# A change to a kernel

A Trainium2 kernel in raw Bass. Each change is traced through the code before it is run; then its result is given, and at the end why.

## The inputs

From the reference program:

~~~python
kernel_name = 'mk_gnn_preln_d4_gnn_r16_f25bb6'
~~~

The reference program's inputs, by name, type and shape:

~~~text
x: float32 [6250, 128]
src: int32 [200000]
dst: int32 [200000]
edge_type_9: int32 [200000]
edge_weight1: float32 [200000, 1]
L1_gnn_W: float32 [256, 128]
L1_gnn_b: float32 [128]
L2_gnn_W_msg: float32 [128, 128]
L2_gnn_b_msg: float32 [128]
L2_gnn_edge_embed: float32 [9, 128]
L2_gnn_W_ih: float32 [384, 128]
L2_gnn_W_hh: float32 [384, 128]
L2_gnn_b_ih: float32 [384]
L2_gnn_b_hh: float32 [384]
L3_gnn_weight: float32 [128, 128]
L3_gnn_att: float32 [1, 4, 64]
~~~

## The kernel

This version passes the check below. Parts that the changes do not touch are left out, as marked.

~~~python
from contextlib import ExitStack
import concourse.bass as bass
from concourse import mybir
from concourse.alu_op_type import AluOpType as ALU
ACT = mybir.ActivationFunctionType
F32 = mybir.dt.float32
BF16 = mybir.dt.bfloat16
I32 = mybir.dt.int32
AX = mybir.AxisListType.X
DVE_ENGINE = mybir.EngineType.DVE
def ceil_div(a, b):
    return -(-a // b)
def build(nc, x, src, dst, edge_type, edge_weight, mean_w, mean_b, msg_w, msg_b, embed, w_ih, w_hh,
          b_ih, b_hh, att_w, att, out):
    P = 128
    NODES, D = x.shape
    (EDGES,) = src.shape
    BLOCKS = ceil_div(NODES, P)
    LAST = NODES - (BLOCKS - 1) * P
    NPAD = BLOCKS * P
    CHUNKS = ceil_div(EDGES, P)
    EPAD = CHUNKS * P
    TAIL = EPAD - EDGES
    RING = 16
    HALF = RING // 2
    ITERS = ceil_div(CHUNKS + BLOCKS - 1, RING)
    STEPS = ITERS * RING
    CT = ceil_div(CHUNKS, P)
    CREST = CHUNKS - (CT - 1) * P
    KT = ceil_div(STEPS, P)
    KW = KT * P
    TYPES = embed.shape[0]
    ROW = D + TYPES
    NOBODY = 1 << 20
    EPS = 1e-5
    HEADS = att.shape[1]
    C = att.shape[2] // 2
    HA = 2 * HEADS
    ROW3 = D + HA
    BIG = 1.0e38
    IT3 = 37
    COLS3 = 2 * RING
    ONEHOT_COLS = IT3 * COLS3
    GATHER_COLS = CHUNKS - ONEHOT_COLS
    QUARTER = 3
    RING3 = 4 * QUARTER
    ROUNDS3 = ceil_div(GATHER_COLS, RING3)
    TAIL3 = GATHER_COLS - (ROUNDS3 - 1) * RING3
    LATE3 = 4
    G3 = 4
    GROUPS3 = COLS3 // G3
    LOWS = 2 * P
    HIGHS = ceil_div(BLOCKS, 2)
    HM = HEADS * HIGHS
    LNG = 6
    NLN = ceil_div(BLOCKS, LNG)
    COPIES = 8
    MROW = D + 1
    Q = 4
    GROUPS = STEPS // Q
    PIECE = LNG // 2
    PIECES = ceil_div(BLOCKS, PIECE)
    OUTSIDE = 200.0
    QW = 256
    NQ = ceil_div(NPAD, QW)
    NATT = ceil_div(BLOCKS, 3)
    FINAL = 7
    FB = BLOCKS // FINAL
    WL = 16 * (11 + 2 * HEADS)
    assert D == P and BLOCKS % FINAL == 0 and KT == CT and LATE3 + ROUNDS3 <= IT3 and TAIL3 > 0
    ctx = ExitStack()
    with ctx:
        def sb(name, shape, dt=F32):
            return ctx.enter_context(nc.sbuf_tensor(name, shape, dt))
        def sem(name):
            return ctx.enter_context(nc.semaphore(name))
        def dram(name, shape, dt=F32):
            return nc.dram_tensor(name, shape, dt).ap()
        dst_pad = dram("dst_pad", (EPAD,), I32)
        src_pad = dram("src_pad", (EPAD,), I32)
        type_pad = dram("type_pad", (EPAD,), I32)
        weight_pad = dram("weight_pad", (EPAD,), F32)
        tables = [dram(f"table{n}", (NPAD, D)) for n in range(2)]
        edge_rows = dram("edge_rows", (KW, 3, P), BF16)
# ... lines 85 to 89 left out
        X = sb("X", [P, BLOCKS, D])
# ... lines 91 to 94 left out
        H = sb("H", [P, BLOCKS, D])
# ... lines 96 to 108 left out
        ones = sb("ones", [P, P])
        pad_i = sb("pad_i", [1, TAIL], I32)
        pad_z = sb("pad_z", [1, TAIL], I32)
        pad_f = sb("pad_f", [1, TAIL], F32)
        first_dst = sb("first_dst", [P, CT], I32)
        prev_dst = sb("prev_dst", [P, CT], I32)
# ... lines 115 to 147 left out
        before = sb("before", [P, BLOCKS])
# ... lines 149 to 172 left out
        PS = ctx.enter_context(nc.psum_tensor("PS", [P, 8, 512], F32))
        consts_set = sem("consts_set")
        copied = sem("copied")
        x_loaded = sem("x_loaded")
        ends_loaded = sem("ends_loaded")
        w_loaded = sem("w_loaded")
        dve_done = sem("dve_done")
# ... lines 180 to 253 left out
        gathered3 = [sem(f"gathered3_{q}") for q in range(4)]
        ring_cleared = sem("ring_cleared")
        src3_loaded = sem("src3_loaded")
        low_made = sem("low_made")
        low_turned = sem("low_turned")
# ... lines 259 to 267 left out
        multiplied3 = sem("multiplied3")
        picked_logits = sem("picked_logits")
        all_logits = sem("all_logits")
        ends_turn = sem("ends_turn")
# ... lines 272 to 283 left out
        HWv = acc[:, 0:BLOCKS * ROW3].rearrange("p (b r) -> p b r", r=ROW3)
        al = hT[:, 0:CHUNKS * HEADS]
        al3 = al.rearrange("p (j h) -> p j h", h=HEADS)
        aj = H[:, :, :].rearrange("p b f -> p (b f)")[:, 0:CHUNKS * HEADS]
        aj3 = aj.rearrange("p (j h) -> p j h", h=HEADS)
        mx = msg[:, 0:CHUNKS * HEADS]
        mx3 = mx.rearrange("p (j h) -> p j h", h=HEADS)
        flat_ring = ring[:, :, :].rearrange("p a b -> p (a b)")
        flat_hot = onehot[:, :, :].rearrange("p a b -> p (a b)")
        dst3 = flat_ring[:, 0:CHUNKS].bitcast(I32)
        prev3 = flat_hot[:, 0:CHUNKS].bitcast(I32)
        not_start = w_step[:, 0:CHUNKS]
        start_low = dst_rel[:, 0:CHUNKS]
        src3 = src_idx[:, 0:CHUNKS]
        AN = CHUNKS * HEADS
        raw3 = flat_ring[:, 0:KW].bitcast(I32)
        low_i = flat_hot[:, 0:KW].bitcast(I32)
        lowT = flat_hot[:, 0:KW // 2].bitcast(BF16)
        B3 = 2 * G3
        taken = [0]
        def part_of_msg(columns):
            taken[0] += columns
            return msg[:, taken[0] - columns:taken[0]]
# ... lines 307 to 310 left out
        lows = type_step[0:1, 0:B3 * P].bitcast(BF16).rearrange("p (n s e) -> p n s e", n=2, e=P)
        parts3 = part_of_msg(3 * HM).bitcast(BF16).rearrange("p (a v m) -> p a v m", a=3, v=2)
        left3 = products[:, 0, 0:2, :]
        spread_bank = (0, 1, 6, 7)
        ones_row = flat_ring[0:1, KW:KW + P // 2].bitcast(BF16)
        dstT = onehot[:, 0:2 * Q, :]
        same = onehot[:, 2 * Q:4 * Q, :]
        picked = flat_ring[:, 0:2 * Q * MROW].rearrange("p (s r) -> p s r", r=MROW)
        sums_out = flat_ring[:, 2 * Q * MROW:(2 * Q + COPIES) * MROW].rearrange("p (s r) -> p s r", r=MROW)
        in_block = type_step
        acc_m = acc[:, 0:BLOCKS * MROW].rearrange("p (b r) -> p b r", r=MROW)
        pieces = [msg[:, n * COPIES * PIECE * MROW:(n + 1) * COPIES * PIECE * MROW] for n in range(2)]
        meanT = onehot[:, :, :].rearrange("p a b -> p (a b)")[:, 0:2 * LNG * P].rearrange("p (n k) -> p n k", n=2)
        rows3_bf = hT[:, 0:3 * KW // 2].bitcast(BF16).rearrange("p (a k) -> p a k", a=3)
        src_high = hT[:, 3 * KW // 2:5 * KW // 2].bitcast(I32)
        src_low = hT[:, 5 * KW // 2:7 * KW // 2].bitcast(I32)
        marks = big[:, 0:CT * P].bitcast(BF16).rearrange("p (t k) -> p t k", k=2 * P)
        ones_bf = big[:, CT * P:CT * P + P // 2].bitcast(BF16)
        rows = [acc[:, n * KW:(n + 1) * KW] for n in range(3)] + [hT[:, 0:KW]]
        rows_i = [r.bitcast(I32) for r in rows]
        acc_d = acc[:, 0:NPAD]
        h_flat = H[:, :, :].rearrange("p b f -> p (b f)")
        def slot(u, w):
            return PS[:, u // 2, (u % 2) * 256:(u % 2) * 256 + w]
        block = ctx.enter_context(nc.Block())
        @block.sync
        def _(sp):
            sp.wait_ge(consts_set, 1)
            for n, (full, pad, tail) in enumerate(((dst_pad, dst, pad_i), (src_pad, src, pad_z), (type_pad, edge_type, pad_z),
                                                   (weight_pad, edge_weight, pad_f))):
                sp.dma_start(full[0:EDGES].rearrange("(a b) -> a b", a=16), pad.rearrange("(a b) -> a b", a=16)
                             ).then_inc(copied, 16)
                sp.dma_start(full[EDGES:EPAD].rearrange("(a b) -> a b", a=1), tail[:, :]).then_inc(copied, 16)
                if n == 0:
                    sp.wait_ge(ring_cleared, 1)
                    sp.dma_start(raw3[0:P - 1, 0:CHUNKS], src[0:(P - 1) * CHUNKS].rearrange("(p j) -> p j", p=P - 1)
                                 ).then_inc(src3_loaded, 16)
                    sp.dma_start(raw3[P - 1:P, 0:CHUNKS - TAIL], src[(P - 1) * CHUNKS:EDGES].rearrange("(p j) -> p j", p=1)
                                 ).then_inc(src3_loaded, 16)
            whole = (BLOCKS - 1) * P
            sp.dma_start(X[:, 0:BLOCKS - 1, :], x[0:whole, :].rearrange("(b p) f -> p b f", p=P)).then_inc(x_loaded, 16)
            sp.dma_start(X[0:LAST, BLOCKS - 1, :], x[whole:NODES, :]).then_inc(x_loaded, 16)
            sp.dma_start(w_mean[:, :, :], mean_w.rearrange("(a f) o -> f a o", a=2)).then_inc(w_loaded, 16)
            sp.dma_start(b_mean[:, :], mean_b.rearrange("(a o) -> a o", a=1).broadcast_to([P, D])
                         ).then_inc(w_loaded, 16)
            sp.dma_start(w3[:, 0:D], att_w).then_inc(w_loaded, 16)
            sp.dma_start(emb[:, :], embed).then_inc(w_loaded, 16)
            sp.dma_start(emb_b[:, :], msg_b.rearrange("(a o) -> a o", a=1).broadcast_to([TYPES, D])).then_inc(w_loaded, 16)
            with nc.allow_non_contiguous_dma("a few columns of biases"):
                sp.dma_start(bcol[:, 0:3], b_ih.rearrange("(g j) -> j g", g=3)).then_inc(w_loaded, 16)
                sp.dma_start(bcol[:, 3:6], b_hh.rearrange("(g j) -> j g", g=3)).then_inc(w_loaded, 16)
                for h in range(HEADS):
                    sp.dma_start(att_cols[h * C:(h + 1) * C, h:h + 1], att[0, h:h + 1, 0:C].rearrange("a c -> c a")
                                 ).then_inc(w_loaded, 16)
                    sp.dma_start(att_cols[h * C:(h + 1) * C, HEADS + h:HEADS + h + 1],
                                 att[0, h:h + 1, C:2 * C].rearrange("a c -> c a")).then_inc(w_loaded, 16)
            def write_table(n, norm, groups):
                for g in groups:
                    sp.wait_ge(ln_relu, NLN * norm + g + 1)
                    b0, b1 = g * LNG, min(BLOCKS, (g + 1) * LNG)
                    sp.dma_start(tables[n][b0 * P:b1 * P, :].rearrange("(b p) f -> p b f", p=P),
                                 H[:, b0:b1, :]).then_inc(table_written, 16)
            sp.wait_ge(low_ready, 1)
            sp.dma_start(low_rows.rearrange("(t p) e -> p t e", p=P), lowT.rearrange("p (t e) -> p t e", e=P)
                         ).then_inc(low_stored, 16)
            write_table(0, 0, range(NLN))
# ... lines 377 to 395 left out
            def load_rows3(i, q):
                sp.dma_start(rows3[:, q * Q:(q + 1) * Q, :],
                             edge_rows[bass.ds(i * RING + q * Q, Q), :, :].rearrange("k a e -> a k e")
                             ).then_inc(rows3_loaded[q], 16)
            for q in range(RING // Q):
                load_rows3(0, q)
            with sp.Fori(0, ITERS - 1) as i:
                for q in range(RING // Q):
                    sp.wait_ge(spread, i * (RING // Q) + (q + 1))
# ... lines 405 to 407 left out
            AHEAD = 6
# ... lines 409 to 415 left out
                                 ).then_inc(pieces_loaded[c % 2], 16)
                if c >= AHEAD and c % 2 == 0:
                    write_table(1, 2, [(c - AHEAD) // 2])
            write_table(1, 2, range((PIECES - 1 - AHEAD) // 2 + 1, NLN))
            sp.wait_ge(added, 2 * STEPS)
            sp.wait_ge(summed, 2 * STEPS)
            sp.wait_ge(staged, 2 * ITERS * 2)
            sp.dma_start(dst3, dst_pad.rearrange("(p j) -> p j", p=P)).then_inc(last_loaded, 16)
            sp.dma_start(prev3[1:P, :], dst_pad[CHUNKS - 1:EPAD - 1].rearrange("(p j) -> p j", p=P - 1)
                         ).then_inc(last_loaded, 16)
            sp.dma_start(prev3[0:1, 1:CHUNKS], dst_pad[0:CHUNKS - 1].rearrange("(p j) -> p j", p=1)
                         ).then_inc(last_loaded, 16)
            with nc.allow_non_contiguous_dma("the first destination of each row"):
                sp.dma_start(first3[:, :], dst_pad.rearrange("(p j) -> p j", p=P)[:, 0:1]).then_inc(last_loaded, 16)
            sp.dma_start(src3[:, 0:CHUNKS], src_pad.rearrange("(p j) -> p j", p=P)).then_inc(last_loaded, 16)
            sp.wait_ge(att_stored, NATT)
            sp.dma_start(logit_table.rearrange("(b p) h -> p b h", p=P), HWv[:, :, D:ROW3]).then_inc(logits_written, 16)
            def load_lows(i, m):
                sp.dma_start(lows[:, m % 2, :, :], low_rows[bass.ds(i * COLS3 + m * 2 * G3, 2 * G3), :].unsqueeze(0)
                             ).then_inc(lows_loaded[m % 2], 16)
            def low_round(i, first):
                for m in range(first, COLS3 // (2 * G3)):
                    sp.wait_ge(low_spread, i * GROUPS3 + 2 * (m - 1))
                    load_lows(i, m)
            for m in range(2):
                load_lows(0, m)
            low_round(0, 2)
            with sp.Fori(1, IT3) as i:
                low_round(i, 0)
            sp.wait_ge(starts_written, 16 * BLOCKS)
            sp.dma_start(aj, start_logits.rearrange("(p j) h -> p (j h)", p=P)).then_inc(filled_back, 16)
            sp.wait_ge(sums_ready, 1)
            sp.dma_start(sums_dram.rearrange("(p j) h -> p (j h)", p=P), mx).then_inc(sums_written, 16)
            for n in range(FINAL):
                sp.wait_ge(out_ready, n + 1)
                b0, b1 = n * FB, min(BLOCKS - 1, (n + 1) * FB)
                sp.dma_start(out[b0 * P:b1 * P, :].rearrange("(b p) f -> p b f", p=P), X[:, b0:b1, :]).then_inc(out_written, 16)
            sp.dma_start(out[whole:NODES, :], X[0:LAST, BLOCKS - 1, :]).then_inc(out_written, 16)
            sp.wait_ge(out_written, 16 * (FINAL + 1))
        @block.gpsimd
        def _(pool):
            pool.memset(pad_i[:, :], NOBODY)
            pool.memset(pad_z[:, :], 0)
            pool.memset(att_cols[:, :], 0.0)
            pool.memset(X[:, BLOCKS - 1, :], 0.0)
            pool.memset(pad_f[:, :], 0.0).then_inc(consts_set, 1)
            pool.iota(iota_k[:, :], pattern=[[1, KW]], base=0, channel_multiplier=0,
                      allow_small_or_imprecise_dtypes=True)
            pool.iota(pidx[:, :], pattern=[[0, 1]], base=0, channel_multiplier=1, allow_small_or_imprecise_dtypes=True)
            pool.iota(kcol[:, :], pattern=[[P, KT]], base=0, channel_multiplier=1,
                      allow_small_or_imprecise_dtypes=True).then_inc(consts_set, 1)
            pool.memset(first_dst[:, :], 0)
            pool.memset(prev_dst[:, :], -P).then_inc(consts_set, 1)
            pool.wait_ge(consts_set, 3)
            with nc.allow_non_contiguous_dma("one number of each chunk"):
                for full, at, off in ((first_dst, 0, 0), (prev_dst, 1, P - 1)):
                    body, tail = P * P, (CT - 1) * P * P
                    pool.dma_start(full[at:P, 0:1], dst[off:off + (P - at) * P].rearrange("(p e) -> p e", e=P)[:, 0:1]
                                   ).then_inc(ends_loaded, 16)
                    lead = off - at * P
                    pool.dma_start(full[:, 1:CT - 1], dst[body + lead:tail + lead].rearrange("(t p e) -> p t e", p=P, e=P)[:, :, 0]
                                   ).then_inc(ends_loaded, 16)
                    pool.dma_start(full[0:CREST - 1, CT - 1:CT],
                                   dst[tail + lead:tail + lead + (CREST - 1) * P].rearrange("(p e) -> p e", e=P)[:, 0:1]
                                   ).then_inc(ends_loaded, 16)
                    z = tail + lead + (CREST - 1) * P
                    pool.dma_start(full[CREST - 1:CREST, CT - 1:CT], dst[z:z + 1].rearrange("(p e) -> p e", p=1)
                                   ).then_inc(ends_loaded, 16)
            pool.wait_ge(copied, 128)
            pool.wait_ge(chunks_known, 1)
            def gather_rows(n, pad):
                view = pad.rearrange("(c e) -> c e", e=P)
                dest = rows[n] if n == 3 else rows_i[n]
                for t in range(KT):
                    pool.indirect_dma_start(dest[:, t * P:(t + 1) * P], None, view,
                                            bass.IndirectOffsetOnAxis(ap=chunk_idx[:, t:t + 1], axis=0)
                                            ).then_inc(rows_gathered[n], 16)
            for n, pad in enumerate((dst_pad, src_pad, type_pad)):
                gather_rows(n, pad)
            def edge_gathers(turn):
                pool.wait_ge(table_written, 16 * NLN * (turn + 1))
                with pool.Fori(0, ITERS) as i:
                    for h in range(2):
                        pool.wait_ge(staged, i * 2 + (2 * ITERS * turn + h + 1))
                        pool.sem_inc(pool_passed, 1)
                        for u in range(h * HALF, (h + 1) * HALF):
                            pool.indirect_dma_start(ring[:, u, 0:D], None, tables[turn],
                                                    bass.IndirectOffsetOnAxis(ap=idx_stage[:, u:u + 1], axis=0)
                                                    ).then_inc(gathered[u], 16)
            edge_gathers(0)
            pool.wait_ge(rows_parted, 48)
            gather_rows(3, weight_pad)
            pool.wait_ge(backs_zeroed, 32 * COPIES)
            def scatter(q):
                for s in range(Q):
                    u = q * Q + s
                    pool.indirect_dma_start(back[u % COPIES], bass.IndirectOffsetOnAxis(ap=idx_stage[:, u:u + 1], axis=0),
                                            sums_out[:, u % COPIES, :], None, compute_op=ALU.add
                                            ).then_inc(scattered[u % COPIES], 16)
            with pool.Fori(0, ITERS) as i:
                for q in range(RING // Q):
                    pool.wait_ge(sums_taken, i * (RING // Q) + (q + 1))
# ... lines 518 to 523 left out
            for b in range(BLOCKS):
                pool.indirect_dma_start(start_logits, bass.IndirectOffsetOnAxis(ap=begin_i[:, b:b + 1], axis=0),
                                        HWv[:, b, D + HEADS:ROW3], None, bounds_check=EPAD - 1, oob_is_err=False
                                        ).then_inc(starts_written, 16)
            pool.wait_ge(logits_written, 16)
# ... lines 529 to 531 left out
            def gather_round(i, columns):
                for q in range(ceil_div(columns, QUARTER)):
                    pool.wait_ge(staged3, i * 4 + (q + 1))
                    pool.sem_inc(pool_passed, 1)
                    for u in range(q * QUARTER, min(columns, (q + 1) * QUARTER)):
                        pool.indirect_dma_start(stage3[:, u, :], None, logit_table,
                                                bass.IndirectOffsetOnAxis(ap=idx_stage[:, u:u + 1], axis=0)
                                                ).then_inc(gathered3[q], 16)
            with pool.Fori(0, ROUNDS3 - 1) as i:
                gather_round(i, RING3)
            gather_round(ROUNDS3 - 1, TAIL3)
            pool.wait_ge(sums_written, 16)
            for b in range(BLOCKS):
                pool.indirect_dma_start(sumsN[:, b, :], None, sums_dram,
                                        bass.IndirectOffsetOnAxis(ap=end_i[:, b:b + 1], axis=0),
                                        bounds_check=EPAD - 1, oob_is_err=False).then_inc(sums_back[b // FB], 16)
        @block.scalar
        def _(act):
            def deviations(n, g):
                b0, b1 = g * LNG, min(BLOCKS, (g + 1) * LNG)
                act.wait_ge(ln_var, NLN * n + g + 1)
                act.activation(sd[:, b0:b1], ve[:, b0:b1], ACT.Sqrt).then_inc(ln_sd, 1)
            def normalize(n, g):
                act.wait_ge(ln_scale, NLN * n + g + 1)
                if g == 0 and n in (1, 3):
                    act.wait_ge(table_written, 16 * NLN * (1 if n == 1 else 2))
                for b in range(g * LNG, min(BLOCKS, (g + 1) * LNG)):
                    ins = act.activation(H[:, b, :], X[:, b, :], ACT.Relu, bias=nmr[:, b:b + 1], scale=rstd[:, b:b + 1])
                ins.then_inc(ln_relu, 1)
            def layer_norm(n):
                deviations(n, 0)
                for g in range(NLN):
                    if g < NLN - 1:
                        deviations(n, g + 1)
                    normalize(n, g)
            def store_h(n):
                for q in range(ceil_div(BLOCKS, 4)):
                    w = min(4, BLOCKS - 4 * q) * P
                    act.wait_ge(h_turned, ceil_div(BLOCKS, 4) * (n - 1) + q + 1)
                    act.activation(hT[:, q * 512:q * 512 + w], PS[:, q % 8, 0:w], ACT.Copy).then_inc(h_stored, 1)
            def edge_stages(turn):
                def stage(i, h):
                    act.activation(idx_stage[:, h * HALF:(h + 1) * HALF], src_idx[:, bass.ds(i * RING + h * HALF, HALF)],
                                   ACT.Copy).then_inc(staged, 1)
                for h in range(2):
                    stage(0, h)
                with act.Fori(0, ITERS - 1) as i:
                    for h in range(2):
                        act.wait_ge(summed, i * RING + (STEPS * turn + (h + 1) * HALF))
                        stage(i + 1, h)
# ... lines 582 to 586 left out
            def turned_out(n, dest, want):
                act.wait_ge(rows_turned, want)
                base = 4 * (n % 2)
                flat = PS[:, base:base + 4, :].rearrange("p a b -> p (a b)")
                act.activation(dest[:, 0:KW], flat[:, 0:KW], ACT.Copy).then_inc(rows_stored, 1)
# ... lines 592 to 603 left out
            GI = RING // Q
            def weigh(i, q):
                act.wait_ge(rows_picked, i * GI + (q + 1))
                for s in range(Q):
                    act.activation(picked[:, (q % 2) * Q + s, 0:D], PS[:, 2 + q % 2, s * P:(s + 1) * P], ACT.Copy,
                                   scale=w_step[:, bass.ds(i * RING + (q * Q + s), 1)])
                act.activation(picked[:, (q % 2) * Q:(q % 2 + 1) * Q, D], in_block[:, bass.ds(i * RING + q * Q, Q)], ACT.Copy
                               ).then_inc(rows_weighted, 1)
            def take(i, q):
                act.wait_ge(equals_summed, i * GI + (q + 1))
                act.wait_ge(places_ready, i * GI + (q + 1))
                for s in range(0, Q, 2):
                    u = q * Q + s
                    for v in (u, u + 1):
                        if not (isinstance(i, int) and i == 0 and v < COPIES):
                            act.wait_ge(scattered[v % COPIES], i * 32 + 16 * (v // COPIES))
                    bank = 4 + 2 * (q % 2) + s // 2
                    ins = act.activation(sums_out[:, u % COPIES:u % COPIES + 2, :],
                                         PS[:, bank, :].rearrange("p (s r) -> p s r", s=2)[:, :, 0:MROW], ACT.Copy)
                ins.then_inc(sums_taken, 1)
            def back_round(i, first):
                for q in range(GI):
                    weigh(i, q)
                    if q or not first:
                        take(i if q else i - 1, (q - 1) % GI)
            back_round(0, True)
            with act.Fori(1, ITERS) as i:
                back_round(i, False)
            take(ITERS - 1, GI - 1)
            store_h(1)
# ... lines 634 to 677 left out
            def quarter(i, q):
                if isinstance(i, int) and i >= ROUNDS3 - 1:
                    return min(QUARTER, max(0, TAIL3 - q * QUARTER)) if i == ROUNDS3 - 1 else 0
                return QUARTER
            def stage3_in(i, q):
                k = quarter(i, q)
                if k:
                    act.activation(idx_stage[:, q * QUARTER:q * QUARTER + k],
                                   src3[:, bass.ds(i * RING3 + (ONEHOT_COLS + q * QUARTER), k)], ACT.Copy).then_inc(staged3, 1)
            def stage3_out(i, q):
                k = quarter(i, q)
                if k:
                    act.wait_ge(gathered3[q], i * (16 * QUARTER) + 16 * k)
                    act.activation(al3[:, bass.ds(i * RING3 + (ONEHOT_COLS + q * QUARTER), k), :],
                                   stage3[:, q * QUARTER:q * QUARTER + k, 0:HEADS], ACT.Copy).then_inc(all_logits, 1)
            def low_hots3(i, g):
                n = i * GROUPS3 + g
                act.wait_ge(low_spread, n + 1)
                if not (isinstance(i, int) and i == 0 and g < 4):
                    act.wait_ge(low_hot[1], n - 3)
                act.activation(apart[:, g % 4, :], PS[:, spread_bank[g % 4], :], ACT.Abs, bias=minus_p[:, 0:1]
                               ).then_inc(low_apart, 1)
                act.wait_ge(low_apart, n + 1)
                if not (isinstance(i, int) and i == 0 and g < 4):
                    act.wait_ge(picked3, n - 3)
                act.activation(low_hots[0][:, g % 4, :], apart[:, g % 4, :], ACT.Relu, bias=1.0, scale=-1.0
                               ).then_inc(low_hot[0], 1)
            def logit_round(i, gathers):
                for q in range(4):
                    for g in range(q * GROUPS3 // 4, (q + 1) * GROUPS3 // 4):
                        low_hots3(i, g)
                    if gathers:
                        r = i - LATE3
                        stage3_out(r, q)
                        if quarter(r + 1 if isinstance(r, int) else r, q):
                            act.wait_ge(all_logits, r * 4 + (q + 1))
                            stage3_in(r + 1, q)
            for q in range(4):
                stage3_in(0, q)
            logit_round(0, False)
            with act.Fori(1, LATE3) as i:
                logit_round(i, False)
            with act.Fori(LATE3, LATE3 + ROUNDS3 - 2) as i:
# ... lines 721 to 730 left out
        def _(pe):
            pe.wait_ge(adv_ready, 1)
            pe.matmul(PS[:, 0, 0:CT], tri[:, :], adv[:, :], start=True, stop=False)
            pe.matmul(PS[:, 0, 0:CT], ones[:, :], adv_sum[:, :], start=False, stop=True).then_inc(adv_summed, 1)
            pe.wait_ge(low_made, 1)
            for t in range(KT):
# ... lines 737 to 753 left out
            def turn_rows(n):
                if n < 3:
                    pe.wait_ge(rows_ready[n], 1)
                else:
                    pe.wait_ge(rows_gathered[3], 16 * KT)
                if n >= 2:
                    pe.wait_ge(rows_stored, n - 1)
                for t in range(KT):
                    ins = pe.transpose(PS[:, 4 * (n % 2) + t // 4, (t % 4) * P:(t % 4 + 1) * P], rows[n][:, t * P:(t + 1) * P],
                                       ident[:, :])
                ins.then_inc(rows_turned, 1)
# ... lines 765 to 767 left out
            def turn_h(n):
                for q in range(ceil_div(BLOCKS, 4)):
                    if q >= 8:
                        pe.wait_ge(h_stored, ceil_div(BLOCKS, 4) * (n - 1) + q - 7)
                    k = min(4, BLOCKS - 4 * q)
                    pe.wait_ge(ln_relu, NLN * n + (4 * q + k - 1) // LNG + 1)
                    for j in range(k):
                        ins = pe.transpose(PS[:, q % 8, j * P:(j + 1) * P], H[:, 4 * q + j, :], ident[:, :])
                    ins.then_inc(h_turned, 1)
                pe.wait_ge(h_stored, ceil_div(BLOCKS, 4) * n)
# ... lines 778 to 801 left out
            GI = RING // Q
            def spread_group(i, q):
                pe.wait_ge(rows3_loaded[q], i * 16 + 16)
                if not (isinstance(i, int) and i == 0 and q == 0):
                    pe.wait_ge(same_raw, i * GI + q)
                r3 = rows3[:, q * Q:(q + 1) * Q, :].rearrange("a s e -> a (s e)")
                pe.matmul(PS[:, 0, :], pick[:, 0, :], r3, start=True, stop=True)
                pe.matmul(PS[:, 1, :], pick[:, 1, :], r3, start=True, stop=True).then_inc(spread, 1)
            def pick_rows(i, q, at):
                pe.wait_ge(picks_ready, i * GI + (q + 1))
                for s in range(Q):
                    ins = pe.matmul(PS[:, 2 + q % 2, s * P:(s + 1) * P], dstT[:, (q % 2) * Q + s, :],
                                    h_flat[:, bass.ds(at[q * Q + s], D)], start=True, stop=True)
                ins.then_inc(rows_picked, 1)
            def sum_equals(i, q):
                pe.wait_ge(rows_weighted, i * GI + (q + 1))
                pe.wait_ge(same_ready, i * GI + (q + 1))
                if not (isinstance(i, int) and i == 0 and q < 2):
                    pe.wait_ge(sums_taken, i * GI + (q - 1))
                for s in range(Q):
                    ins = pe.matmul(PS[:, 4 + 2 * (q % 2) + s // 2, (s % 2) * 256:(s % 2) * 256 + MROW],
                                    same[:, (q % 2) * Q + s, :], picked[:, (q % 2) * Q + s, :], start=True, stop=True)
                ins.then_inc(equals_summed, 1)
            def back_round(i, first, last):
                _, at = nc.values_load_multi_w_load_instructions(
                    off_row[0:1, bass.ds(i * RING, RING)], engines=[mybir.EngineType.PE], min_val=0,
                    max_val=(BLOCKS - 1) * D,
                    skip_runtime_bounds_check_because="the blocks are clamped where the offsets are made")
                for q in range(GI):
                    if q or not first:
                        sum_equals(i if q else i - 1, (q - 1) % GI)
                    if q < GI - 1 or not last:
                        spread_group(i if q < GI - 1 else i + 1, (q + 1) % GI)
                    pick_rows(i, q, at)
# ... lines 836 to 849 left out
            def turn_means(g):
                pe.wait_ge(mean_ready, g + 1)
                if g >= 2:
                    pe.wait_ge(mean_stored, g - 1)
                for j, b in enumerate(range(g * LNG, min(BLOCKS, (g + 1) * LNG))):
                    ins = pe.transpose(PS[:, 2 * (g % 2) + j // 4, (j % 4) * P:(j % 4 + 1) * P], acc_m[:, b, 0:D], ident[:, :])
                ins.then_inc(mean_turned, 1)
            def through_weights(g):
                pe.wait_ge(mean_stored, g + 1)
                if g >= 2:
                    pe.wait_ge(mean_added, g - 1)
                for j, b in enumerate(range(g * LNG, min(BLOCKS, (g + 1) * LNG))):
                    to = PS[:, 4 + 2 * (g % 2) + j // 4, (j % 4) * P:(j % 4 + 1) * P]
                    pe.matmul(to, hT[:, b * P:(b + 1) * P], w_mean[:, 0, :], start=True, stop=False)
                    ins = pe.matmul(to, meanT[:, g % 2, j * P:(j + 1) * P], w_mean[:, 1, :], start=False, stop=True)
                ins.then_inc(mean_summed, 1)
# ... lines 866 to 887 left out
            def turn_gru(q):
                k = min(QW, NPAD - QW * q) // P
                pe.wait_ge(gru_ready, q + 1)
                if q >= 2:
                    pe.wait_ge(gru_added, q - 1)
                for j in range(k):
                    ins = pe.transpose(PS[:, q % 2, j * P:(j + 1) * P], gate[:, q % 2, 3, j * P:(j + 1) * P], ident[:, :])
                ins.then_inc(gru_turned, 1)
# ... lines 896 to 922 left out
            def spread_low(i, g):
                pe.wait_ge(lows_loaded[(g // 2) % 2], i * (16 * GROUPS3 // 4) + 16 * (g // 4 + 1))
                if not (isinstance(i, int) and i == 0 and g < 4):
                    pe.wait_ge(low_apart, i * GROUPS3 + (g - 3))
                pe.matmul(PS[:, spread_bank[g % 4], :], ones_row,
                          lows[:, (g // 2) % 2, (g % 2) * G3:(g % 2 + 1) * G3, :].rearrange("p s e -> p (s e)"),
                          start=True, stop=True).then_inc(low_spread, 1)
            def pick_logits(i, g):
                for v in range(2):
                    pe.wait_ge(low_hot[v], i * GROUPS3 + (g + 1))
                if not (isinstance(i, int) and i == 0 and g < 4):
                    pe.wait_ge(multiplied3, i * (GROUPS3 // 2) + (g // 2 - 1))
                for s in range(G3):
                    for v in range(2):
                        for a in range(3):
                            ins = pe.matmul(PS[:, 2 + g % 4, s * P:s * P + HM], low_hots[v][:, g % 4, s * P:(s + 1) * P],
                                            parts3[:, a, v, :], start=(v == 0 and a == 0), stop=(v == 1 and a == 2))
                ins.then_inc(picked3, 1)
            AHEAD3 = 3
            def pick_round(i, last):
                for g in range(GROUPS3):
                    if g + AHEAD3 < GROUPS3 or not last:
                        spread_low(i, g + AHEAD3)
                    pick_logits(i, g)
# ... lines 947 to 963 left out
        def _(dve):
            steps_of_dve = [0]
            def link(ins):
                steps_of_dve[0] += 1
                ins.then_inc(dve_done, 1)
                dve.wait_ge(dve_done, steps_of_dve[0])
            dve.wait_ge(consts_set, 2)
            dve.memset(flat_ring[:, 0:KW], 0.0).then_inc(ring_cleared, 1)
            dve.memset(ones[:, :], 1.0)
            dve.tensor_scalar(minus_p[:, :], pidx[:, :], -1.0, None, ALU.mult)
# ... lines 974 to 977 left out
            link(dve.tensor_scalar(pad_start[:, :], pidx[:, :], float(CREST), 1.0e6, ALU.is_ge, ALU.mult))
            dve.wait_ge(ends_loaded, 128)
            dve.tensor_scalar(dump[:, :], pidx[:, :], float(NPAD), None, ALU.add)
            dve.tensor_scalar(pick[:, 0, :], ones[0:3, :], pidx[0:3, 0:1], 2.0, ALU.mult, ALU.is_equal)
# ... lines 982 to 993 left out
            for t in range(CT):
                dve.memset(vw_before[:, t, 0:1], float(t))
            dve.wait_ge(src3_loaded, 32)
            link(dve.tensor_scalar(low_i, raw3, LOWS - 1, None, ALU.bitwise_and))
            dve.tensor_copy(flat_ring[:, 0:KW], low_i).then_inc(low_made, 1)
# ... lines 999 to 1016 left out
            def moments(n, g):
                b0, b1 = g * LNG, min(BLOCKS, (g + 1) * LNG)
                for b in range(b0, b1):
                    ins = dve.bn_stats(stats[:, b, :], X[:, b, :])
                link(ins)
                for b in range(b0, b1):
                    ins = dve.bn_aggr(mv[:, b, :], stats[:, b, :])
                link(ins)
                if g == 0 and n:
                    dve.wait_ge(ln_relu, NLN * n)
                dve.tensor_scalar(ve[:, b0:b1], mv[:, b0:b1, 1], EPS, None, ALU.add).then_inc(ln_var, 1)
            def scales(n, g):
                b0, b1 = g * LNG, min(BLOCKS, (g + 1) * LNG)
                dve.wait_ge(ln_sd, NLN * n + g + 1)
                link(dve.reciprocal(rstd[:, b0:b1], sd[:, b0:b1]))
                dve.scalar_tensor_tensor(out=nmr[:, b0:b1], in0=mv[:, b0:b1, 0], scalar=-1.0,
                                         in1=rstd[:, b0:b1], op0=ALU.mult, op1=ALU.mult).then_inc(ln_scale, 1)
            def layer_norm(n, update=None):
                for g in range(NLN):
                    if update:
                        link(update(slice(g * LNG, min(BLOCKS, (g + 1) * LNG))))
                    moments(n, g)
                    if g:
                        scales(n, g - 1)
                scales(n, NLN - 1)
# ... lines 1042 to 1058 left out
            def edge_adds(turn):
                width = (ROW, D)[turn]
                def hots(i, h):
                    k = bass.ds(i * RING + h * HALF, HALF)
                    us = slice(h * HALF, (h + 1) * HALF)
                    lane = iota_k[:, 0:P].unsqueeze(1).broadcast_to([P, HALF, P])
                    rel = dst_rel[:, k].unsqueeze(2).broadcast_to([P, HALF, P])
                    ins = dve.tensor_tensor(onehot[:, us, :], lane, rel, ALU.is_equal)
                    if turn == 0:
                        kinds = iota_k[:, 0:TYPES].unsqueeze(1).broadcast_to([P, HALF, TYPES])
                        kind = type_step[:, k].unsqueeze(2).broadcast_to([P, HALF, TYPES])
                        ins = dve.tensor_tensor(ring[:, us, D:ROW], kinds, kind, ALU.is_equal)
                    ins.then_inc(hot_ready, 1)
                def adds(i, h, at):
                    for s in range(HALF):
                        u = h * HALF + s
                        if u % 2 == 0:
                            dve.wait_ge(summed, i * RING + (STEPS * turn + u + 2))
                        dve.wait_ge(added, i * RING + (STEPS * turn + u))
                        a = acc[:, bass.ds(at[u], width)]
                        dve.tensor_tensor(a, a, slot(u, width), ALU.add).then_inc(added, 1)
                def body(i, more):
                    _, at = nc.values_load_multi_w_load_instructions(
                        off_row[0:1, bass.ds(i * RING, RING)], engines=[DVE_ENGINE], min_val=0,
                        max_val=(BLOCKS - 1) * width,
                        skip_runtime_bounds_check_because="the blocks are clamped where the offsets are made")
                    hots(i, 1)
                    adds(i, 0, at)
                    if more:
                        hots(i + 1, 0)
                    adds(i, 1, at)
                hots(0, 0)
                with dve.Fori(0, ITERS - 1) as i:
                    body(i, True)
                body(ITERS - 1, False)
                dve.wait_ge(added, STEPS * (turn + 1))
            dve.wait_ge(rows_stored, 3)
# ... lines 1096 to 1104 left out
            GI = RING // Q
# ... lines 1106 to 1133 left out
            for q in range(GI):
                mark(0, q)
            with dve.Fori(1, ITERS) as i:
                for q in range(GI):
                    mark(i, q)
# ... lines 1139 to 1158 left out
            def add_means(g):
                b0, b1 = g * LNG, min(BLOCKS, (g + 1) * LNG)
                dve.wait_ge(mean_summed, g + 1)
                xs = X[:, b0:b1, :].rearrange("p b f -> p (b f)")
                dve.tensor_tensor(xs, xs, PS[:, 4 + 2 * (g % 2):6 + 2 * (g % 2), :].rearrange("p a b -> p (a b)")[:, 0:(b1 - b0) * P],
                                  ALU.add).then_inc(mean_added, 1)
                dve.wait_ge(mean_added, g + 1)
                moments(2, g)
# ... lines 1167 to 1195 left out
            def gru_add(q):
                k = min(QW, NPAD - QW * q) // P
                dve.wait_ge(gru_turned, q + 1)
                dve.tensor_tensor(X[:, 2 * q:2 * q + k, :].rearrange("p b f -> p (b f)"),
                                  X[:, 2 * q:2 * q + k, :].rearrange("p b f -> p (b f)"), PS[:, q % 2, 0:k * P], ALU.add
                                  ).then_inc(gru_added, 1)
# ... lines 1202 to 1233 left out
            def low_hots_second(i, g):
                dve.wait_ge(low_apart, i * GROUPS3 + (g + 1))
                if not (isinstance(i, int) and i == 0 and g < 4):
                    dve.wait_ge(picked3, i * GROUPS3 + (g - 3))
                dve.tensor_scalar(low_hots[1][:, g % 4, :], apart[:, g % 4, :], float(P), None, ALU.is_equal
                                  ).then_inc(low_hot[1], 1)
            def high_hots3(i, m):
                dve.tensor_tensor(highs[:, m % 2, :, :], iota_k[:, 0:HIGHS].unsqueeze(1).broadcast_to([P, B3, HIGHS]),
                                  src3[:, bass.ds(i * COLS3 + m * B3, B3)].unsqueeze(2).broadcast_to([P, B3, HIGHS]),
                                  ALU.is_equal).then_inc(high_hot, 1)
            def take_logits(i, last):
                M3 = GROUPS3 // 2
                for m in range(M3):
                    more = m < M3 - 1 or not last
                    if more:
                        low_hots_second(i, 2 * m + 2)
                        low_hots_second(i, 2 * m + 3)
                    dve.wait_ge(high_hot, i * M3 + (m + 1))
                    dve.wait_ge(picked3, i * GROUPS3 + (2 * m + 2))
                    dve.tensor_tensor(
                        products[:, m % 2, :, :].rearrange("p s (h b) -> p s h b", h=HEADS),
                        PS[:, 2 + 2 * (m % 2):4 + 2 * (m % 2), :].rearrange("p c (s m) -> p (c s) m", m=P)[:, :, 0:HM].rearrange(
                            "p s (h b) -> p s h b", h=HEADS),
                        highs[:, m % 2, :, :].unsqueeze(2).broadcast_to([P, B3, HEADS, HIGHS]),
                        ALU.mult).then_inc(multiplied3, 1)
                    if more:
                        high_hots3(i, m + 1)
                    dve.wait_ge(multiplied3, i * M3 + (m + 1))
                    dve.tensor_reduce(al3[:, bass.ds(i * COLS3 + m * B3, B3), :],
                                      products[:, m % 2, :, :].rearrange("p s (h b) -> p s h b", h=HEADS), AX, ALU.add
                                      ).then_inc(picked_logits, 1)
            low_hots_second(0, 0)
            low_hots_second(0, 1)
            high_hots3(0, 0)
            take_logits(0, False)
            with dve.Fori(1, IT3 - 1) as i:
                take_logits(i, False)
            take_logits(IT3 - 1, True)
            dve.wait_ge(picked_logits, IT3 * GROUPS3 // 2)
            dve.wait_ge(first_back, 16)
            dve.wait_ge(filled_back, 16)
            for h in range(HEADS):
                ins = dve.tensor_tensor_scan(aj3[:, :, h], not_start, aj3[:, :, h], first_logits[:, HEADS + h:HEADS + h + 1],
                                             ALU.mult, ALU.add)
            link(ins)
            dve.wait_ge(all_logits, (ROUNDS3 - 1) * 4 + ceil_div(TAIL3, QUARTER))
            a = al[:, 0:AN]
            link(dve.tensor_tensor(a, a, aj, ALU.add))
            link(dve.scalar_tensor_tensor(out=a, in0=a, scalar=0.2, in1=a, op0=ALU.mult, op1=ALU.max))
            for h in range(HEADS):
                ins = dve.tensor_tensor_scan(mx3[:, :, h], start_low, al3[:, 0:CHUNKS, h], -BIG, ALU.add, ALU.max)
            link(ins)
            dve.tensor_copy(row_ends[:, 0:HEADS], mx3[:, CHUNKS - 1, :])
            for h in range(1, HEADS):
                dve.tensor_copy(row_ends[:, HEADS + h:HEADS + h + 1], row_ends[:, HEADS:HEADS + 1])
            dve.tensor_copy(carry[:, 0:1], pidx[:, :]).then_inc(ends_turn, 1)
            dve.wait_ge(turned3, 1)
            link(dve.tensor_copy(rowT[:, 0:2, :].rearrange("p a b -> p (a b)"), PS[0:HEADS, 0, 0:2 * P]))
            dve.memset(rowT[:, 2, 0:1], -BIG)
            link(dve.tensor_tensor_scan(rowT[:, 3, :], rowT[:, 1, :], rowT[:, 0, :], -BIG, ALU.add, ALU.max))
            dve.tensor_copy(rowT[:, 2, 1:P], rowT[:, 3, 0:P - 1]).then_inc(carry_row, 1)
            dve.wait_ge(turned3, 2)
            link(dve.tensor_copy(carry[:, 0:HEADS], PS[:, 1, 0:HEADS]))
            for h in range(HEADS):
                ins = dve.tensor_tensor_scan(mx3[:, :, h], start_low, al3[:, 0:CHUNKS, h], carry[:, h:h + 1], ALU.add, ALU.max)
            link(ins)
            link(dve.tensor_tensor(aj[:, HEADS:AN], mx[:, 0:AN - HEADS], mx[:, HEADS:AN], ALU.subtract))
            link(dve.tensor_tensor(aj[:, 0:HEADS], carry[:, 0:HEADS], mx[:, 0:HEADS], ALU.subtract))
            dve.tensor_tensor(aj3, aj3, start_low.unsqueeze(2).broadcast_to([P, CHUNKS, HEADS]), ALU.add).then_inc(exp_in, 1)
            dve.tensor_tensor(a, a, mx, ALU.subtract).then_inc(exp_in, 1)
            link(dve.tensor_tensor(rowT[:, 5, :], rowT[:, 2, :], rowT[:, 3, :], ALU.subtract))
            dve.tensor_tensor(rowT[:, 5, :], rowT[:, 5, :], rowT[:, 1, :], ALU.add).then_inc(exp_in, 1)
            dve.wait_ge(exp_out, 3)
            for h in range(HEADS):
                ins = dve.tensor_tensor_scan(mx3[:, :, h], aj3[:, :, h], al3[:, 0:CHUNKS, h], 0.0, ALU.mult, ALU.add)
            link(ins)
            dve.tensor_copy(row_ends[:, 2 * HEADS:3 * HEADS], mx3[:, CHUNKS - 1, :]).then_inc(ends_turn, 1)
            dve.wait_ge(turned3, 3)
            link(dve.tensor_copy(rowT[:, 4, :], PS[0:HEADS, 2, 0:P]))
# ... lines 1313 to 1317 left out
            for h in range(HEADS):
                ins = dve.tensor_tensor_scan(mx3[:, :, h], aj3[:, :, h], al3[:, 0:CHUNKS, h], carry[:, HEADS + h:HEADS + h + 1],
                                             ALU.mult, ALU.add)
            ins.then_inc(sums_ready, 1)
# ... lines 1322 to 1330 left out
_NAMES = ["x", "src", "dst", "edge_type_9", "edge_weight1", "L1_gnn_W", "L1_gnn_b", "L2_gnn_W_msg", "L2_gnn_b_msg",
          "L2_gnn_edge_embed", "L2_gnn_W_ih", "L2_gnn_W_hh", "L2_gnn_b_ih", "L2_gnn_b_hh", "L3_gnn_weight", "L3_gnn_att"]
def kernel(**inputs):
    import numpy as np
    import concourse.bacc as bacc
    from concourse.bass_utils import run_bass_kernel_spmd as run
    nc = bacc.Bacc("TRN2", target_bir_lowering=False, num_devices=1)
    arrays, args = {}, []
    for name in _NAMES:
# ... lines 1340 to 1343 left out
        args.append(nc.dram_tensor(f"in_{name}", a.shape, mybir.dt.from_np(a.dtype), kind="ExternalInput").ap())
    out = nc.dram_tensor("out", inputs["x"].shape, F32, kind="ExternalOutput").ap()
# ... lines 1346 to 1348 left out
~~~

## The check

Each version is built for the chip and then run in the instruction-level simulator with its race detector on. The run must end, and the outputs must be finite and agree with the reference within bounds. A version can fail by a data race, a semaphore race, a deadlock, NaN or inf, wrong values, a read of memory that it has not written, or a refusal by the build. The simulator fills memory that was never written with NaN and refuses most reads of bytes that still belong to an earlier tile.

## Change 1, to the kernel above

~~~diff
--- before.py
+++ after.py
@@ -46,7 +46,7 @@
     RING3 = 4 * QUARTER
     ROUNDS3 = ceil_div(GATHER_COLS, RING3)
     TAIL3 = GATHER_COLS - (ROUNDS3 - 1) * RING3
-    LATE3 = 4
+    LATE3 = 5
     G3 = 4
     GROUPS3 = COLS3 // G3
     LOWS = 2 * P
@@ -335,18 +335,18 @@
         block = ctx.enter_context(nc.Block())
         @block.sync
         def _(sp):
+            sp.wait_ge(ring_cleared, 1)
+            sp.dma_start(raw3[0:P - 1, 0:CHUNKS], src[0:(P - 1) * CHUNKS].rearrange("(p j) -> p j", p=P - 1)
+                         ).then_inc(src3_loaded, 16)
+            sp.dma_start(raw3[P - 1:P, 0:CHUNKS - TAIL], src[(P - 1) * CHUNKS:EDGES].rearrange("(p j) -> p j", p=1)
+                         ).then_inc(src3_loaded, 16)
             sp.wait_ge(consts_set, 1)
-            for n, (full, pad, tail) in enumerate(((dst_pad, dst, pad_i), (src_pad, src, pad_z), (type_pad, edge_type, pad_z),
-                                                   (weight_pad, edge_weight, pad_f))):
+            sp.wait_ge(ends_loaded, 128)
+            for full, pad, tail in ((dst_pad, dst, pad_i), (src_pad, src, pad_z), (type_pad, edge_type, pad_z),
+                                    (weight_pad, edge_weight, pad_f)):
                 sp.dma_start(full[0:EDGES].rearrange("(a b) -> a b", a=16), pad.rearrange("(a b) -> a b", a=16)
                              ).then_inc(copied, 16)
                 sp.dma_start(full[EDGES:EPAD].rearrange("(a b) -> a b", a=1), tail[:, :]).then_inc(copied, 16)
-                if n == 0:
-                    sp.wait_ge(ring_cleared, 1)
-                    sp.dma_start(raw3[0:P - 1, 0:CHUNKS], src[0:(P - 1) * CHUNKS].rearrange("(p j) -> p j", p=P - 1)
-                                 ).then_inc(src3_loaded, 16)
-                    sp.dma_start(raw3[P - 1:P, 0:CHUNKS - TAIL], src[(P - 1) * CHUNKS:EDGES].rearrange("(p j) -> p j", p=1)
-                                 ).then_inc(src3_loaded, 16)
             whole = (BLOCKS - 1) * P
             sp.dma_start(X[:, 0:BLOCKS - 1, :], x[0:whole, :].rearrange("(b p) f -> p b f", p=P)).then_inc(x_loaded, 16)
             sp.dma_start(X[0:LAST, BLOCKS - 1, :], x[whole:NODES, :]).then_inc(x_loaded, 16)
@@ -1266,16 +1266,18 @@
             low_hots_second(0, 1)
             high_hots3(0, 0)
             take_logits(0, False)
-            with dve.Fori(1, IT3 - 1) as i:
+            with dve.Fori(1, IT3 // 2) as i:
                 take_logits(i, False)
-            take_logits(IT3 - 1, True)
-            dve.wait_ge(picked_logits, IT3 * GROUPS3 // 2)
             dve.wait_ge(first_back, 16)
             dve.wait_ge(filled_back, 16)
             for h in range(HEADS):
                 ins = dve.tensor_tensor_scan(aj3[:, :, h], not_start, aj3[:, :, h], first_logits[:, HEADS + h:HEADS + h + 1],
                                              ALU.mult, ALU.add)
             link(ins)
+            with dve.Fori(IT3 // 2, IT3 - 1) as i:
+                take_logits(i, False)
+            take_logits(IT3 - 1, True)
+            dve.wait_ge(picked_logits, IT3 * GROUPS3 // 2)
             dve.wait_ge(all_logits, (ROUNDS3 - 1) * 4 + ceil_div(TAIL3, QUARTER))
             a = al[:, 0:AN]
             link(dve.tensor_tensor(a, a, aj, ALU.add))
~~~

### Trace

1. The diff, in order.
 - `LATE3` goes from 4 to 5. It touches the assert `LATE3 + ROUNDS3 <= IT3` and ACT's logit rounds, which handle `staged3`, `gathered3` and `all_logits`.
 - On SP, the two `raw3` loads (in `flat_ring`, semaphore `src3_loaded`) move ahead of the pad copies, behind `ring_cleared`.
 - On SP, `ends_loaded` 128 becomes a new wait before the four pad copies (`copied`).
 - On DVE, the take loop is cut at `IT3 // 2` = 18. The waits on `first_back` and `filled_back` and the scan over `aj3` move between the halves. The last round and the `picked_logits` wait come after them.

2. `LATE3`. ACT runs `logit_round(0, False)`, then rounds 1 to 4 without gathers, then rounds from 5 with `r = i - LATE3`, so r starts at 0 as before.
 For r = 0, q = 0 the wait is `gathered3[0]` at 0 + 16*3 = 48: three gathers of one quarter, which Pool issues after `staged3` reaches 1. `stage3_in(0, q)` for all four quarters is issued before any round, so a later start only leaves Pool idle longer.
 The assert needs `ROUNDS3 <= 32`. It is not evaluated here; the old assert allowed 33. The tail rounds lie in left-out lines 721 to 730 and are not judged.

3. SP's opening. Can `ring_cleared` depend on something that SP now issues later? DVE starts with `dve.wait_ge(consts_set, 2)` and then `dve.memset(flat_ring[:, 0:KW], 0.0).then_inc(ring_cleared, 1)`. Pool raises `consts_set` to 2 with memsets and iotas and waits for nothing before that. The clear therefore arrives without SP, and the load into `raw3` stays behind the clear of the same bytes. DVE's reader still has `dve.wait_ge(src3_loaded, 32)`, and two loads of 16 meet it. Nothing is lost there.

4. The wait `sp.wait_ge(ends_loaded, 128)`. Pool issues four DMAs for each of two arrays, 8 * 16 = 128, behind `consts_set` 3 only, and reads `dst` in DRAM directly. `pool.wait_ge(copied, 128)` comes after those DMAs are issued, so SP waits for Pool's earlier work and Pool then waits for SP's copies; no cycle forms. `copied` still collects 4 * 2 * 16 = 128. The pad tiles are ready by the retained `consts_set` wait.

5. The DVE move: what does `filled_back` need? Its one printed increment is on SP:
 `sp.dma_start(aj, start_logits...).then_inc(filled_back, 16)`, preceded by `sp.wait_ge(starts_written, 16 * BLOCKS)`, and that is preceded by
 `with sp.Fori(1, IT3) as i: low_round(i, 0)`.
 SP therefore has to get through every low round up to i = 36 before it issues this DMA. Each round waits `low_spread >= i * GROUPS3 + 2 * (m - 1)`. GROUPS3 = 32 / 4 = 8, and m runs 0 to 3. The last wait is 36*8 + 4 = 292.
 The question is whether PE can bring `low_spread` to 292 while DVE stands after round 17.

6. What DVE has given by then. Rounds 0 to 17 have run. In each, step m issues `low_hots_second(i, 2 * m + 2)` and `(i, 2 * m + 3)`. At i = 17, m = 3 these are g = 8 and 9, global groups 144 and 145. The prologue gave groups 0 and 1, so `low_hot[1]` stands at 146. `multiplied3` is 18 * 4 = 72. Both freeze once DVE waits on `filled_back`.

7. What PE can do. `pick_logits(i, g)` waits `low_hot[v] >= i * GROUPS3 + (g + 1)`.
 - Group 144 (i = 18, g = 0) needs 145: met. `multiplied3` must be 18*4 + 0 - 1 = 71: met.
 - Group 145 needs 146: met.
 - Group 146 (i = 18, g = 2) needs `low_hot[1]` 147: only DVE's next `low_hots_second` gives it, and that sits in round 18, behind the scan.
 `pick_round` issues `spread_low(i, g + AHEAD3)` before `pick_logits(i, g)`, with AHEAD3 = 3. Before blocking at group 146, PE has spread group 149. `low_spread` can therefore reach 150 and no more, as PE's later instructions stand behind the blocked wait.

8. Is 150 reachable, and does SP get stuck short of the end? Group 149 (i = 18, g = 5) needs `lows_loaded[0]` at 18*32 + 16*2 = 608, which SP's i = 18, m = 2 load supplies after its `low_spread` wait of 146. That is available. ACT's `low_apart` 146 is also reachable, since its `low_hot[1]` waits trail by three groups.
 SP then runs i = 18, m = 3 (wait 148), i = 19, m = 0 (wait 150) and stops at i = 19, m = 1, which wants 152. The store to `aj` lies 17 further rounds on.

9. Could another path break the circle? ACT increments `low_hot[0]`, while `low_hot[1]` has its printed increment only in DVE's `low_hots_second`. The Fori bodies unroll in order on each engine, and DVE's `dve.wait_ge(filled_back, 16)` stands before `with dve.Fori(IT3 // 2, IT3 - 1)`. In the old order DVE had finished every round first, so PE and SP could drain before that wait. The circle closes: DVE waits for SP's DMA, SP for `low_spread` from PE, PE for `low_hot[1]` from DVE. No timing avoids it. This is the unsatisfiable set of waits that the Trainium skill's page "Debugging Trainium Hangs" names as a usual cause of a kernel-level hang.

10. Other aspects of the move. `aj3` is a view of `H` and the later add reads it after both halves; `al3` writes are disjoint from it. These are moot.

11. Weighing. The SP reorder closes on `ring_cleared`, `src3_loaded` and Pool's own end loads. The assert on `LATE3` leaves a small chance of a build refusal, because it was not evaluated. The circle of step 9 holds on every schedule, so the forecast is a stop around round 18 of the logit picking, with no output produced.

Verdict before the run: it deadlocks (chance of passing: 3 in 100).

### Result

The version deadlocked.

~~~text
DeadlockException: Deadlock detected!
simulate(): machine quiescent with 9 timeline(s) still parked — deadlock:
  Core 0: PE waits for DVE, DVE waits for SP, SP waits for PE.
  The program has branches, so an instruction said to be still to come may never run.
  Core 0: PE is stuck at I-4638 (EventSemaphore, just before kernel.py:938): low_hot1 (Sem227) is 146 and must be >= 147. DVE I-7378 (TensorScalarPtr, kernel.py:1238) would add 1, but comes 8 instructions after I-7360, where DVE is stuck; 13 more instructions would add to it.
  Core 0: DVE is stuck at I-7360 (TensorScalarPtr, kernel.py:1274): filled_back (Sem209) is 0 and must be >= 16. SP I-443 (DMACopy, kernel.py:446) would add 16, but comes 10 instructions after I-7693, where SP is stuck.
  Core 0: SP is stuck at I-7693 (FusedRegOps, just before kernel.py:434): low_spread (Sem224) is 150 and must be >= 152. PE I-4563 (Matmult, kernel.py:927) adds 1 on each pass of its loop, and PE is stuck in that loop at I-4638; 12 more instructions would add to it.
  Core 0: PL is stuck at I-1052 (EventSemaphore, just before kernel.py:537): staged3 (Sem210) is 59 and must be >= 60. ACT I-2443 (Activation, kernel.py:685) adds 1 on each pass of its loop, and ACT is stuck in that loop at I-2521; 6 more instructions would add to it.
  Core 0: ACT
~~~

## Trying a fix

Step 9 found this circle; PE's `low_hot1` 146 against 147, SP's `low_spread` 150 against 152 and DVE's `filled_back` 0 against 16 match steps 6 to 8. The `aj` load must precede SP's round 18, which keeps the early scan and leaves the clearest ordering behind earlier users of `H`.

~~~diff
--- before.py
+++ after.py
@@ -441,8 +441,10 @@
                 load_lows(0, m)
             low_round(0, 2)
-            with sp.Fori(1, IT3) as i:
+            with sp.Fori(1, IT3 // 2) as i:
                 low_round(i, 0)
             sp.wait_ge(starts_written, 16 * BLOCKS)
             sp.dma_start(aj, start_logits.rearrange("(p j) h -> p (j h)", p=P)).then_inc(filled_back, 16)
+            with sp.Fori(IT3 // 2, IT3) as i:
+                low_round(i, 0)
             sp.wait_ge(sums_ready, 1)
             sp.dma_start(sums_dram.rearrange("(p j) h -> p (j h)", p=P), mx).then_inc(sums_written, 16)
~~~

SP's round 17 needs `low_spread` 140, which comes before DVE's scan. Pool issues the `starts_written` scatters before its `staged3` waits, so SP can pass and load round 18 while DVE waits. Every low round still runs once. The new risks are a left-out user of `H` during the rounds, which would race with the early load, and the left-out tail rounds that `LATE3` shifts. Neither shows in the printed lines. Chance of passing: 86 in 100.

The patched version passed the check.

The run confirms that splitting SP's loop opens the circle, in the simulator and not on a chip. The patch cures the fault and keeps the early scan; SP's later low rounds now stand behind `starts_written`. "must precede SP's round 18" is false: round 18 waits at most for 148, which is reachable, so the load could also stand between rounds 18 and 19. The run showed no race over the left-out users of `H`.

## Why change 1 failed

The deciding rule comes from code and message: an engine's increments behind its own blocked wait cannot happen until that wait is met, and here the wait could be met only with their help. In the passing kernel the wait on `filled_back` came after `take_logits(IT3 - 1, True)`, when DVE owed PE nothing more for the logit picking. A chip would hang too; the Trainium skill's hang page names unsatisfiable semaphore waits as a cause. No chip was run.

The trace in hindsight. The forecast was right. Steps 5 to 8 decided it: their 146, 147, 150 and 152 recount correctly and equal the message's values.

Step 9 has one false clause: "The Fori bodies unroll in order on each engine". The message speaks of instructions that add 1 "on each pass of its loop", so these are runtime loops; the order within each engine, and the finding, stand.

The result settles the doubt about the assert in step 2 and step 11: the build accepted `LATE3` of 5. The failing run did not reach the unseen tail rounds (721 to 730); the patched version keeps `LATE3` of 5 and the SP reorder, and passed with them.

To carry over. When a wait is moved into the middle of a loop that feeds other engines, find the instruction that increments it and count whether that engine can reach it with the increments the waiting engine has made so far.
